# A change to a kernel

A Trainium2 kernel in raw Bass. Each change is traced through the code before it is run; then its result is given, and at the end why.

## The inputs

From the reference program:

~~~python
kernel_name = 'mk_rec_standalone_d1_rec_r8_69cc1f'
_drawn_inputs = setup_inputs
def setup_inputs(seed: int=0):
    np.random.seed(seed)
    _w = jnp.asarray
    def _rec_inputs():
        import jax
        import jax.numpy as jnp
        _rk = jax.random.key(seed)
        r_bottom_output = -0.000185639 + 0.999941 * jax.random.normal(jax.random.fold_in(_rk, 1), (2048, 27, 128), jnp.float32)
        r_bottom_mlp_output = -1.39393e-06 + 0.999914 * jax.random.normal(jax.random.fold_in(_rk, 2), (2048, 128), jnp.float32)
        return (r_bottom_output, r_bottom_mlp_output)
    r_bottom_output, r_bottom_mlp_output = _rec_inputs()
    def _L0_rec_setup():
        import jax, jax.numpy as jnp
        import numpy as np
        B, F, D = (4096, 27, 128)
        NUM_PAIRS = F * (F - 1) // 2
        NUM_INTER = D + NUM_PAIRS + 1
        MLP_SIZES = [1024, 1024, 512, 256]
        OUT_DIM = 1
        _TRIL_I, _TRIL_J = np.tril_indices(F, -1)
        def _interact(bottom_output, bottom_mlp_output):
            dots = jnp.einsum('bfd,bgd->bfg', bottom_output, bottom_output)
            pairs = dots[:, _TRIL_I, _TRIL_J]
            pad = jnp.zeros((bottom_mlp_output.shape[0], 1), bottom_mlp_output.dtype)
            return jnp.concatenate([bottom_mlp_output, pairs, pad], axis=1)
        key = jax.random.key(seed)
        ks = jax.random.split(key, 16)
        inp = {'bottom_output': jax.random.normal(ks[0], (B, F, D), jnp.float32), 'bottom_mlp_output': jax.random.normal(ks[1], (B, D), jnp.float32)}
        dims = [NUM_INTER] + MLP_SIZES
        k = 2
        for li in range(len(MLP_SIZES)):
            fan_in, fan_out = (dims[li], dims[li + 1])
            w = jax.random.normal(ks[k], (fan_out, fan_in), jnp.float32) / np.sqrt(fan_in)
            if li == 0:
                w = w.at[:, -1].set(0.0)
            inp[f'w{li}'] = w
            inp[f'b{li}'] = jnp.zeros((fan_out,), jnp.float32)
            k += 1
        inp['w_out'] = jax.random.normal(ks[k], (OUT_DIM, MLP_SIZES[-1]), jnp.float32) / np.sqrt(MLP_SIZES[-1])
        inp['b_out'] = jnp.zeros((OUT_DIM,), jnp.float32)
        return inp
    _L0_rec_all = _L0_rec_setup()
    _L0_rec_in = {k: v for k, v in _L0_rec_all.items() if k in ('w0', 'b0', 'w1', 'b1', 'w2', 'b2', 'w3', 'b3', 'w_out', 'b_out')}
    del _L0_rec_all
    return {'r_bottom_output': r_bottom_output, 'r_bottom_mlp_output': r_bottom_mlp_output, 'L0_rec_w0': _L0_rec_in['w0'], 'L0_rec_b0': _L0_rec_in['b0'], 'L0_rec_w1': _L0_rec_in['w1'], 'L0_rec_b1': _L0_rec_in['b1'], 'L0_rec_w2': _L0_rec_in['w2'], 'L0_rec_b2': _L0_rec_in['b2'], 'L0_rec_w3': _L0_rec_in['w3'], 'L0_rec_b3': _L0_rec_in['b3'], 'L0_rec_w_out': _L0_rec_in['w_out'], 'L0_rec_b_out': _L0_rec_in['b_out']}
def setup_inputs(seed=0):
    import zlib
    import numpy as np
    out = dict(_drawn_inputs(seed))
    spreads = {'L0_rec_b0': (0.0, 0.8),
     'L0_rec_b1': (0.0, 0.8),
     'L0_rec_b2': (0.0, 0.761),
     'L0_rec_b3': (0.0, 0.678)}
    factors = {}
    for name, (base, spread) in spreads.items():
        noise = np.random.default_rng([zlib.crc32(name.encode()), seed]).standard_normal(out[name].shape)
        drawn = base * np.exp(spread * noise) if base else spread * noise
        out[name] = jnp.asarray(drawn.astype(out[name].dtype))
    for name, factor in factors.items():
        out[name] = (out[name] * factor).astype(out[name].dtype)
    return out
~~~

## The kernel

This version passes the check below. Parts that the changes do not touch are left out, as marked.

~~~python
from contextlib import ExitStack
import concourse.bass as bass
from concourse import mybir
F32 = mybir.dt.float32
F32R = mybir.dt.float32r
ALU = mybir.AluOpType
ACT = mybir.ActivationFunctionType
BATCH, FEATS, DIM = 2048, 27, 128
PAIRS = FEATS * (FEATS - 1) // 2
LAYERS = [(DIM + PAIRS + 1, 1024), (1024, 1024), (1024, 512), (512, 256)]
P = 128
CHUNK = 256
CHUNKS = BATCH // CHUNK
GROUP = 4
RUN = CHUNK // GROUP
GROUP_ROWS = GROUP * FEATS
QUAD = 32
UNIT_GROUPS = 4
UNIT_COLS = UNIT_GROUPS * GROUP_ROWS
UNITS = RUN // UNIT_GROUPS
ROWS_RING = 4
K_TILES = [-(-k // P) for k, _ in LAYERS]
M_TILES = [m // P for _, m in LAYERS]
TILE0 = [sum(K_TILES[j] * M_TILES[j] for j in range(n)) for n in range(5)]
K_LAST = LAYERS[0][0] - 3 * P
W0_GROUPS = TILE0[1] // 4
W_GROUPS = TILE0[4] // 4 + 1
W0_ALL, SMALL, W1_ALL = list(range(W0_GROUPS)), [W0_GROUPS], list(range(9, 25))
W2_ALL, W3_ALL = list(range(25, 33)), list(range(33, 35))
ORDER = W0_ALL + SMALL + W1_ALL + W2_ALL + W3_ALL
BEFORE_CHUNK, LATE_WEIGHTS = ORDER.index(W1_ALL[0]), ORDER.index(W2_ALL[0])
FIRST_SLOT = [sum(M_TILES[:n]) for n in range(4)]
SLOTS = sum(M_TILES)
LAST_LAYER = [(0, 0, 3), (1, 0, 2), (0, 3, 4), (1, 2, 4)]
ACC_RING, TURN_RING, GRAM_RING = 2, 2, 2
GRAM_BANKS = 2
XT_RING, XT_LAG = 4, 2
assert ACC_RING + TURN_RING + GRAM_RING * GRAM_BANKS == 8 and SLOTS % ACC_RING == 0
HOOK, FIRST_HOOK = 9, 6
GATHER_AFTER, FIRST_UNIT, LATE_HOOK = 6, 12, 38
FULL_ROWS = 112
EARLY_SLOTS = 8
ACT_QUADS = 3
OUT_UNIT = 2
def groups_for(layer, m):
    first = ORDER.index([W0_ALL, W1_ALL, W2_ALL, W3_ALL][layer][0])
    return first + (m + 1) * K_TILES[layer] // 4
def slot_of(layer, m):
    return FIRST_SLOT[layer] + m
def pair_pieces():
    out = []
    for a in range(1, FEATS):
        q, b = a * (a - 1) // 2, 0
        while b < a:
            n = min(a - b, P - (q + b) % P)
            out.append((a, b, n, q + b))
            b += n
    return out
PIECES = pair_pieces()
PIECES_OF = [sum(q // P == t for _, _, _, q in PIECES) for t in range(3)]
def unit_steps(n):
    steps, g = [], n - XT_LAG
    if n < UNITS:
        steps.append(("turn", n))
    if g >= 1:
        steps.append(("sum", g - 1))
    if g >= 0:
        steps.append(("gram", g))
    if g == UNITS - 1:
        steps.append(("sum", g))
    return steps
def first_steps():
    steps = []
    for u in range(UNITS + XT_LAG):
        steps += unit_steps(u)
    steps.append(("mlp",))
    for n in range(BEFORE_CHUNK):
        steps.append(("weights", n))
        if n == GATHER_AFTER:
            steps.append(("gather",))
    return steps + [("pairs",)]
def first_hooks():
    places = [FIRST_UNIT + 2 * i for i in range(4)] + [FIRST_UNIT + 8 + 4 * i // 3 for i in range(UNITS + XT_LAG - 4)]
    hooks = [[] for _ in range(LATE_HOOK + W_GROUPS - LATE_WEIGHTS)]
    for n in range(BEFORE_CHUNK, LATE_WEIGHTS):
        hooks[n - BEFORE_CHUNK].append(("weights", n))
    for u, place in enumerate(places):
        hooks[place] += unit_steps(u)
    for n in range(LATE_WEIGHTS, W_GROUPS):
        hooks[LATE_HOOK + n - LATE_WEIGHTS].append(("weights", n))
    assert places[-1] < LATE_HOOK
    return hooks
def chunk_steps(gram, first=False):
    steps, done = [], 0
    hooks = first_hooks() if first else [unit_steps(u) for u in range(UNITS + XT_LAG)] if gram else []
# ... lines 96 to 118 left out
def dlrm_program(nc, x, x_mlp, w0, b0, w1, b1, w2, b2, w3, b3, w_out, b_out, y):
    weights = [w0, w1, w2, w3]
    biases = [b0, b1, b2, b3]
    with ExitStack() as ctx:
        def sb(name, shape, dt=F32):
            return ctx.enter_context(nc.sbuf_tensor(name, shape, dt))
        def sem(name):
            return ctx.enter_context(nc.semaphore(name))
        def shared(*specs):
            with ExitStack() as inner:
                return [inner.enter_context(nc.sbuf_tensor(n, s, F32)) for n, s in specs]
# ... lines 130 to 134 left out
        h_full = sb("h_full", [P, 2, CHUNK])
        h_a = sb("h_a", [P, 8, 2, CHUNK], F32R)
        early_rows, = shared(("early_rows", [P, EARLY_SLOTS, UNIT_GROUPS, DIM]))
        h_b = sb("h_b", [P, 8, 2, CHUNK], F32R)
        rows = sb("rows", [P, ROWS_RING, UNIT_GROUPS, DIM])
        mlp_rows = sb("mlp_rows", [P, 2, P])
        xt = sb("xt", [P, XT_RING, UNIT_GROUPS, 2, GROUP * QUAD], F32R)
        parts = sb("parts", [P, 2, 2, UNIT_GROUPS, QUAD])
        low_t = sb("low_t", [P, 2, UNIT_GROUPS, QUAD])
        grams = sb("grams", [P, FEATS, RUN])
        ident = sb("ident", [P, P])
        stage_small = sb("stage_small", [24, P])
        y_row = sb("y_row", [1, CHUNK])
# ... lines 148 to 150 left out
        acc = ctx.enter_context(nc.psum_tensor("acc", [P, ACC_RING, 512], F32))
        turned_ps = ctx.enter_context(nc.psum_tensor("turned_ps", [P, TURN_RING, 512], F32))
        gram_ps = ctx.enter_context(nc.psum_tensor("gram_ps", [P, GRAM_RING * GRAM_BANKS, 512], F32))
# ... lines 154 to 163 left out
        xt_zeroed = sem("xt_zeroed")
        parts_zeroed = sem("parts_zeroed")
        w_turned = sem("w_turned")
        w_hi_done = sem("w_hi_done")
        w_done = sem("w_done")
        turned = sem("turned")
        xt_hi_done = sem("xt_hi_done")
        xt_done = sem("xt_done")
        gram_done = sem("gram_done")
        parts_done = sem("parts_done")
        last_part_done = sem("last_part_done")
        low_turned = sem("low_turned")
        sum_done = sem("sum_done")
        grams_done = sem("grams_done")
        spilled = sem("spilled")
        gathered = [sem(f"gathered{t}") for t in range(3)]
# ... lines 180 to 200 left out
        blocks = nc.dram_tensor("blocks", (GROUP, FEATS, FEATS, RUN), F32).ap()
        pair_rows = blocks.rearrange("s f g r -> f g s r")
        def slot_count(c, slot):
            return c * SLOTS + slot + 1
        def acc_slot(slot):
            return acc[:, slot % ACC_RING, 0:CHUNK]
        mlp_bank = turned_ps[:, 0, 0:CHUNK]
        out_bank = turned_ps[0:1, OUT_UNIT % TURN_RING, 0:CHUNK]
        def in_tile(layer, k, part):
            kk = K_LAST if layer == 0 and k == 3 else P
            src = x0 if layer == 0 else h_b if layer == 2 else h_a
            return src[0:kk, k, part, :]
        def weight(part, layer, m, k):
            kk = K_LAST if layer == 0 and k == 3 else P
            t = TILE0[layer] + m * K_TILES[layer] + k
            return part[0:kk, t * P:(t + 1) * P]
        def weight_bank(n):
            return gram_ps[:, n % (GRAM_RING * GRAM_BANKS), :]
        def raw_rows(n):
            k = 512 if n == 0 else LAYERS[n][0]
            return w_raw[:, TILE0[n] * P:TILE0[n + 1] * P].rearrange("p (m k) -> p m k", k=k)
        def xt_part(u, h):
            return xt[:, u % XT_RING, :, h, :].rearrange("p j (s f) -> p j s f", s=GROUP)[:, :, :, 0:FEATS]
        def turned_cols(u):
            return turned_ps[:, u % TURN_RING, 0:UNIT_COLS].rearrange("p (j s f) -> p j s f", s=GROUP, f=FEATS)
        def quad_of(s):
            return slice(QUAD * s, QUAD * s + FEATS)
        def gram_found(u, s):
            b = u % GRAM_RING * GRAM_BANKS
            return gram_ps[quad_of(s), b:b + GRAM_BANKS, :].rearrange("p a (b h n) -> p h (a b) n", h=2, n=P)[
                :, :, :, QUAD * s:QUAD * s + FEATS]
        def gather_piece(engine, a, b, n, q):
            dst = pairs[q % P:q % P + n, q // P, :].rearrange("p (s r) -> p s r", s=GROUP)
            engine.dma_start(dst, pair_rows[a, b:b + n]).then_inc(gathered[q // P], 16)
        def early_rows_of(u):
            if u < EARLY_SLOTS:
                return early_rows[:, u]
            u -= EARLY_SLOTS
            return rows[:, u] if u < ROWS_RING else early_rows[:, u - ROWS_RING]
        def tile_of_group(g):
            return 4 * (g if g < W0_GROUPS else g - 1)
        def cols(ap):
            return ap.rearrange("p (s i) -> p s i", s=GROUP)
        def by_sample(ap):
            return ap.rearrange("p (i s) -> p s i", s=GROUP)
        block = ctx.enter_context(nc.Block())
        @block.sync
        def _(sp):
            def load_early(u):
                if u >= EARLY_SLOTS + ROWS_RING:
                    sp.wait_ge(turned, u - EARLY_SLOTS - ROWS_RING + 1)
                sp.dma_start(early_rows_of(u)[0:FULL_ROWS], x_full[0, u]).then_inc(early_loaded[u], 16)
            def load_rows(d, u):
                if isinstance(d, int) and d == 1 and u < ROWS_RING:
                    sp.wait_ge(turned, EARLY_SLOTS + u + 1)
                else:
                    sp.wait_ge(turned, d * UNITS + u + 1 - ROWS_RING)
                r = u % ROWS_RING
                sp.dma_start(rows[0:GROUP_ROWS, r], x_view[d, u]).then_inc(rows_loaded[r], 16)
            def load_weights(layer, w, m0, m1, loaded):
                sp.dma_start(raw_rows(layer)[:, m0:m1, :],
                             w.rearrange("(m p) k -> p m k", p=P)[:, m0:m1, :]).then_inc(loaded, 16)
            def spill(d):
                sp.wait_ge(grams_done, d * UNITS + UNITS)
                for s in range(GROUP):
                    sp.dma_start(blocks[s], grams[quad_of(s)]).then_inc(spilled, 16)
            def gather(d, pieces=PIECES):
                sp.wait_ge(spilled, (d + 1) * GROUP * 16)
                if isinstance(d, int) and d == 0:
                    sp.wait_ge(pairs_zeroed, 1)
                for piece in pieces:
                    gather_piece(sp, *piece)
            def load_mlp(d):
                sp.dma_start(mlp_rows[:, :, :], mlp_view[d]).then_inc(mlp_loaded, 16)
            def store_y(c):
                sp.wait_ge(out_drained, c + 1)
                sp.dma_start(y_view[c], y_row[:, :]).then_inc(y_stored, 16)
            def chunk(c):
                sp.wait_ge(mlp_turned, c + 1)
                load_mlp(c + 1)
                for u in range(ROWS_RING, UNITS):
                    load_rows(c + 1, u)
                    if u == 7 and not (isinstance(c, int) and c == 0):
                        store_y(c - 1)
                spill(c + 1)
                gather(c + 1)
                if not (isinstance(c, int) and c == CHUNKS - 2):
                    for u in range(ROWS_RING):
                        load_rows(c + 2, u)
# ... lines 290 to 292 left out
            for i in range(2):
                sp.dma_start(raw_rows(0)[:, 4 * i:4 * i + 4, 0:LAYERS[0][0]], w0_rows[:, 4 * i:4 * i + 4, :]).then_inc(w0_loaded[i], 16)
                load_early(10 + i)
            for u in range(12, UNITS):
# ... lines 297 to 299 left out
            for b, m in zip(biases + [w_out], M_TILES + [2]):
                src = b.rearrange("o (m p) -> (o m) p", p=P) if b is w_out else b.rearrange("(m p) -> m p", p=P)
                sp.dma_start(stage_small[r:r + m, :], src).then_inc(small_loaded, 16)
                r += m
            sp.dma_start(bout[:, :], b_out.rearrange("(o n) -> o n", o=1)).then_inc(small_loaded, 16)
            for i in range(3):
                load_weights(1, w1, 2 * i, 2 * i + 2, w1_loaded[i])
# ... lines 307 to 319 left out
            store_y(CHUNKS - 1)
            sp.wait_ge(y_stored, 16 * CHUNKS)
        @block.gpsimd
        def _(pool):
            nc.gpsimd.memset(ident[:], 0.0).then_inc(ident_ready, 1)
            pool.wait_ge(ident_ready, 1)
            nc.gpsimd.affine_select(out=ident[:], in_=ident[:], compare_op=ALU.not_equal, fill=1.0, base=0,
                                    pattern=[[-1, P]], channel_multiplier=1).then_inc(ident_ready, 1)
            nc.gpsimd.memset(pairs[:], 0.0).then_inc(pairs_zeroed, 1)
            def add_parts(d, u):
                n = d * UNITS + u + 1
                hh, hl = parts[:, u % 2, 0], parts[:, u % 2, 1]
                pool.wait_ge(parts_done, n)
                pool.wait_ge(last_part_done, n)
                nc.gpsimd.tensor_tensor(hh, hh, hl, ALU.add).then_inc(sum_done, 1)
                pool.wait_ge(sum_done, n)
                pool.wait_ge(low_turned, n)
                if not (isinstance(d, int) and d == 0) and u == 0:
                    pool.wait_ge(spilled, d * GROUP * 16)
                nc.gpsimd.tensor_tensor(
                    grams[:, :, u * UNIT_GROUPS:(u + 1) * UNIT_GROUPS].rearrange("p g j -> p j g"),
                    parts[:, u % 2, 0, :, 0:FEATS], low_t[:, u % 2, :, 0:FEATS], ALU.add).then_inc(grams_done, 1)
            def chunk(d):
                for u in range(UNITS):
                    add_parts(d, u)
            chunk(0)
            chunk(1)
            with pool.Fori(2, CHUNKS) as d:
                chunk(d)
        @block.tensor
        def _(pe):
            def turn_weights(n):
                g, bank, ring = ORDER[n], weight_bank(n), GRAM_RING * GRAM_BANKS
                if n == 0:
                    pe.wait_ge(parts_done, UNITS)
                    pe.wait_ge(last_part_done, UNITS)
                elif ring <= n < LATE_WEIGHTS:
                    pe.wait_ge(w_done, n + 1 - ring)
                elif n == LATE_WEIGHTS:
                    pe.wait_ge(parts_done, 2 * UNITS)
                    pe.wait_ge(last_part_done, 2 * UNITS)
                elif n >= LATE_WEIGHTS + ring:
                    pe.wait_ge(w_done, n + 1 - ring)
                if g == W0_GROUPS:
                    pe.wait_ge(small_loaded, 6 * 16)
                    last = nc.tensor.transpose(bank[:, 0:24], stage_small[0:24, :], ident[0:24, 0:24])
                    last.then_inc(w_turned, 1)
                    return
                if g < W0_GROUPS:
                    layer, m, part = 0, g, 0
                    if g % 4 == 0:
                        pe.wait_ge(w0_loaded[g // 4], 16)
                else:
                    row, part = (g - W0_GROUPS - 1) // 2, (g - W0_GROUPS - 1) % 2
                    if row < 8:
                        layer, m, loaded = 1, row, w1_loaded[row // 2]
                    elif row < 12:
                        layer, m, loaded = 2, row - 8, w2_loaded[(row - 8) // 2]
                    else:
                        layer, m, part, loaded = 3, g - W3_ALL[0], 0, w3_loaded
                    if part == 0:
                        pe.wait_ge(loaded, 16)
                src = raw_rows(layer)[:, m, :]
                for k in range(4):
                    kk = K_LAST if layer == 0 and k == 3 else P
                    at = (4 * part + k) * P
                    last = nc.tensor.transpose(bank[0:kk, k * P:(k + 1) * P], src[:, at:at + kk], ident[:])
                last.then_inc(w_turned, 1)
            def turn_rows(u, src):
                for j in range(UNIT_GROUPS):
                    last = nc.tensor.transpose(turned_ps[:, u % TURN_RING, j * GROUP_ROWS:(j + 1) * GROUP_ROWS],
                                               src[0:GROUP_ROWS, j, :], ident[0:GROUP_ROWS, 0:GROUP_ROWS])
                last.then_inc(turned, 1)
            def turn_early(u):
                pe.wait_ge(early_loaded[u], 16)
                if u >= TURN_RING:
                    pe.wait_ge(xt_done, u + 1 - TURN_RING)
                turn_rows(u, early_rows_of(u))
            def turn(d, u):
                r = u % ROWS_RING
                pe.wait_ge(rows_loaded[r], ((d - 1) * (UNITS // ROWS_RING) + u // ROWS_RING + 1) * 16)
                pe.wait_ge(xt_done, d * UNITS + u + 1 - TURN_RING)
                if u == 0:
                    pe.wait_ge(mlp_done, d)
                if u == OUT_UNIT and not (isinstance(d, int) and d < 2):
                    pe.wait_ge(out_drained, d - 1)
                turn_rows(u, rows[:, r])
            def gram(d, u):
                pe.wait_ge(xt_done, d * UNITS + u + 1)
                if isinstance(d, int) and d == 0 and u < GRAM_RING:
                    if u == 0:
                        pe.wait_ge(xt_zeroed, 1)
                else:
                    pe.wait_ge(parts_done, d * UNITS + u + 1 - GRAM_RING)
                    pe.wait_ge(last_part_done, d * UNITS + u + 1 - GRAM_RING)
                if isinstance(d, int) and d == 1 and u == 0:
                    pe.wait_ge(w_done, LATE_WEIGHTS)
                for j in range(UNIT_GROUPS):
                    at = j % 2 * 2 * P
                    last = nc.tensor.matmul(gram_ps[:, u % GRAM_RING * GRAM_BANKS + j // 2, at:at + 2 * P], xt[:, u % XT_RING, j, 0],
                                            xt[:, u % XT_RING, j].rearrange("p h n -> p (h n)"), start=True, stop=True)
                last.then_inc(gram_done, 1)
            def turn_mlp(d):
                pe.wait_ge(mlp_loaded, (d + 1) * 16)
                pe.wait_ge(xt_done, (d + 1) * UNITS)
                for t in range(2):
                    last = nc.tensor.transpose(mlp_bank[:, t * P:(t + 1) * P], mlp_rows[:, t, :], ident[:])
                last.then_inc(mlp_turned, 1)
            def products(c, layer, m, k0, k1):
                slot = slot_of(layer, m)
                if k0 == 0:
                    if isinstance(c, int) and c == 0:
                        pe.wait_ge(w_done, groups_for(layer, m))
                    if not (isinstance(c, int) and c == 0 and slot < ACC_RING):
                        pe.wait_ge(drained, slot_count(c, slot) - ACC_RING)
# ... lines 435 to 445 left out
                if k1 == K_TILES[layer]:
                    last.then_inc(filled, 1)
            def out_row(c):
                last_units = isinstance(c, int) and c >= CHUNKS - 2
                pe.wait_ge(xt_done, CHUNKS * UNITS if last_units else (c + 2) * UNITS + OUT_UNIT - TURN_RING + 1)
                pe.wait_ge(summed_done, c + 1)
                for part in range(2):
                    last = nc.tensor.matmul(out_bank, ones[:], h_a[:, 4, part, :], start=(part == 0), stop=(part == 1))
                last.then_inc(out_filled, 1)
            def chunk(c):
                ends = isinstance(c, int) and c == CHUNKS - 1
                for step in chunk_steps(not ends, isinstance(c, int) and c == 0):
                    if step[0] == "mm":
                        products(c, *step[1:])
                    elif step[0] == "turn":
                        turn(c + 1, step[1])
                    elif step[0] == "gram":
                        gram(c + 1, step[1])
                    elif step[0] == "weights":
                        turn_weights(step[1])
                    elif step[0] == "out" and not (isinstance(c, int) and c == 0):
                        out_row(c - 1)
                    elif step[0] == "mlp":
                        turn_mlp(c + 1)
            pe.wait_ge(ident_ready, 2)
            for step in first_steps():
                if step[0] == "turn":
                    turn_early(step[1])
                elif step[0] == "gram":
                    gram(0, step[1])
                elif step[0] == "weights":
                    turn_weights(step[1])
                elif step[0] == "mlp":
                    turn_mlp(0)
            chunk(0)
            with pe.Fori(1, CHUNKS - 1) as c:
                chunk(c)
            chunk(CHUNKS - 1)
            out_row(CHUNKS - 1)
        @block.scalar
        def _(act):
            def weights_hi(n):
                g, bank = ORDER[n], weight_bank(n)
                act.wait_ge(w_turned, n + 1)
                t = tile_of_group(g)
                if g == W0_GROUPS:
                    last = nc.scalar.activation(small_t[:], bank[:, 0:24], ACT.Copy)
                elif g < W0_GROUPS:
                    nc.scalar.activation(w_hi[:, t * P:(t + 3) * P], bank[:, 0:3 * P], ACT.Copy)
                    last = nc.scalar.activation(w_hi[0:K_LAST, (t + 3) * P:(t + 4) * P],
                                                bank[0:K_LAST, 3 * P:4 * P], ACT.Copy)
                else:
                    last = nc.scalar.activation(w_hi[:, t * P:(t + 4) * P], bank, ACT.Copy)
                last.then_inc(w_hi_done, 1)
            def turned_hi(d, u):
                act.wait_ge(turned, d * UNITS + u + 1)
                if not (isinstance(d, int) and d == 0 and u < XT_RING):
                    act.wait_ge(gram_done, d * UNITS + u + 1 - XT_RING)
                nc.scalar.activation(xt_part(u, 0), turned_cols(u), ACT.Copy).then_inc(xt_hi_done, 1)
            def gram_parts(d, u):
                act.wait_ge(gram_done, d * UNITS + u + 1)
                if not (isinstance(d, int) and d == 0 and u < 2):
                    act.wait_ge(grams_done, d * UNITS + u - 1)
                else:
                    act.wait_ge(parts_zeroed, 1)
                for s in range(ACT_QUADS):
                    last = nc.scalar.activation(parts[quad_of(s), u % 2, :, :, 0:FEATS], gram_found(u, s), ACT.Copy)
                last.then_inc(parts_done, 1)
            def drain(c, layer, m):
                slot = slot_of(layer, m)
                act.wait_ge(filled, slot_count(c, slot))
                if isinstance(c, int) and c == 0 and slot == 0:
                    act.wait_ge(w_hi_done, BEFORE_CHUNK)
                if not (isinstance(c, int) and c == 0 and slot < 2):
                    act.wait_ge(split_done, slot_count(c, slot) - 2)
                nc.scalar.activation(h_full[:, slot % 2, :], acc_slot(slot), ACT.Relu,
                                     bias=small_t[:, slot:slot + 1]).then_inc(drained, 1)
            def mlp_hi(d):
                act.wait_ge(mlp_turned, d + 1)
                nc.scalar.activation(cols(x0[:, 0, 0, :]), by_sample(mlp_bank), ACT.Copy).then_inc(mlp_hi_done, 1)
            def pairs_hi(d):
                for t in range(3):
                    act.wait_ge(gathered[t], (d + 1) * 16 * PIECES_OF[t])
                    nc.scalar.activation(x0[:, 1 + t, 0, :], pairs[:, t, :], ACT.Copy).then_inc(pairs_hi_done, 1)
            def out_row(c):
                act.wait_ge(out_filled, c + 1)
                if not (isinstance(c, int) and c == 0):
                    act.wait_ge(y_stored, c * 16)
                nc.scalar.activation(by_sample(y_row[:, :]), cols(out_bank), ACT.Identity,
                                     bias=bout[:, :]).then_inc(out_drained, 1)
            def chunk(c):
                ends = isinstance(c, int) and c == CHUNKS - 1
                for step in chunk_steps(not ends, isinstance(c, int) and c == 0):
                    if step[0] == "mm":
                        _, layer, m, _, k1 = step
                        if k1 == K_TILES[layer]:
                            drain(c, layer, m)
                    elif step[0] == "turn":
                        turned_hi(c + 1, step[1])
                    elif step[0] == "gram":
                        gram_parts(c + 1, step[1])
                    elif step[0] == "weights":
                        weights_hi(step[1])
                    elif step[0] == "mlp":
                        mlp_hi(c + 1)
                    elif step[0] == "pairs":
                        pairs_hi(c + 1)
                    elif step[0] == "out" and not (isinstance(c, int) and c == 0):
                        out_row(c - 1)
            for step in first_steps():
                if step[0] == "turn":
                    turned_hi(0, step[1])
                elif step[0] == "gram":
                    gram_parts(0, step[1])
                elif step[0] == "gather":
                    act.wait_ge(spilled, GROUP * 16)
                    act.wait_ge(pairs_zeroed, 1)
                    for piece in [piece for i, piece in enumerate(PIECES) if i % 7 in (1, 3, 5)]:
                        gather_piece(nc.scalar, *piece)
                elif step[0] == "weights":
# ... lines 566 to 576 left out
        def _(dve):
            def weights_lo(n):
                g, bank = ORDER[n], weight_bank(n)
                dve.wait_ge(w_hi_done, n + 1)
                t = tile_of_group(g)
                if g == W0_GROUPS:
                    last = nc.vector.tensor_scalar(ones[:], ident[:, 0:1], 0.0, 1.0, ALU.mult, ALU.add)
                elif g < W0_GROUPS:
                    a, b = t * P, (t + 3) * P
                    nc.vector.tensor_tensor(w_lo[:, a:b], bank[:, 0:3 * P], w_hi[:, a:b].bitcast(F32), ALU.subtract)
                    a, b = b, b + P
                    last = nc.vector.tensor_tensor(w_lo[0:K_LAST, a:b], bank[0:K_LAST, 3 * P:4 * P],
                                                   w_hi[0:K_LAST, a:b].bitcast(F32), ALU.subtract)
                else:
                    a, b = t * P, (t + 4) * P
                    last = nc.vector.tensor_tensor(w_lo[:, a:b], bank, w_hi[:, a:b].bitcast(F32), ALU.subtract)
                last.then_inc(w_done, 1)
            def turned_lo(d, u):
                dve.wait_ge(xt_hi_done, d * UNITS + u + 1)
                nc.vector.tensor_tensor(xt_part(u, 1), turned_cols(u), xt_part(u, 0).bitcast(F32),
                                        ALU.subtract).then_inc(xt_done, 1)
            def last_part(d, u):
                dve.wait_ge(gram_done, d * UNITS + u + 1)
                if not (isinstance(d, int) and d == 0 and u < 2):
                    dve.wait_ge(grams_done, d * UNITS + u - 1)
                else:
                    dve.wait_ge(parts_zeroed, 1)
                for s in range(ACT_QUADS, GROUP):
                    last = nc.vector.tensor_copy(parts[quad_of(s), u % 2, :, :, 0:FEATS], gram_found(u, s))
                last.then_inc(last_part_done, 1)
            def turn_low(d, u):
                n = d * UNITS + u + 1
                dve.wait_ge(parts_done, n)
                dve.wait_ge(last_part_done, n)
                if not (isinstance(d, int) and d == 0 and u < 2):
                    dve.wait_ge(grams_done, n - 2)
                if u == 0 and not (isinstance(d, int) and d < 2):
                    dve.wait_ge(summed_done, d - 1)
                nc.vector.transpose(low_t[:, u % 2].rearrange("p j g -> p (j g)"),
                                    parts[:, u % 2, 1].rearrange("p j g -> p (j g)")).then_inc(low_turned, 1)
            def split(c, layer, m):
                slot, h = slot_of(layer, m), h_b if layer == 1 else h_a
                full, high, low = h_full[:, slot % 2, :], h[:, m, 0, :], h[:, m, 1, :]
                dve.wait_ge(drained, slot_count(c, slot))
                nc.vector.tensor_copy(high, full).then_inc(high_done, 1)
                dve.wait_ge(high_done, c * FIRST_SLOT[3] + slot + 1)
                nc.vector.tensor_tensor(low, full, high.bitcast(F32), ALU.subtract).then_inc(split_done, 1)
            def weigh(c, m):
                slot = slot_of(3, m)
                weighted = low_t.rearrange("p r j g -> p (r j g)")
                full, w = h_full[:, slot % 2, :], small_t[:, SLOTS + m:SLOTS + m + 1]
                dve.wait_ge(drained, slot_count(c, slot))
                if m == 0:
                    ends = isinstance(c, int) and c == CHUNKS - 1
                    dve.wait_ge(grams_done, (c + (1 if ends else 2)) * UNITS)
                    nc.vector.tensor_scalar(weighted, full, w, None, ALU.mult).then_inc(split_done, 1)
                    return
                dve.wait_ge(split_done, slot_count(c, slot) - 1)
                nc.vector.scalar_tensor_tensor(weighted, full, w, weighted, ALU.mult,
                                               ALU.add).then_inc(split_done, 1)
                dve.wait_ge(split_done, slot_count(c, slot))
                nc.vector.tensor_copy(h_a[:, 4, 0, :], weighted).then_inc(summed_hi_done, 1)
                dve.wait_ge(summed_hi_done, c + 1)
                nc.vector.tensor_tensor(h_a[:, 4, 1, :], weighted, h_a[:, 4, 0, :].bitcast(F32),
                                        ALU.subtract).then_inc(summed_done, 1)
            def mlp_lo(d):
                dve.wait_ge(mlp_hi_done, d + 1)
                nc.vector.tensor_tensor(cols(x0[:, 0, 1, :]), by_sample(mlp_bank), cols(x0[:, 0, 0, :].bitcast(F32)),
                                        ALU.subtract).then_inc(mlp_done, 1)
            def pairs_lo(d):
                for t in range(3):
                    dve.wait_ge(pairs_hi_done, d * 3 + t + 1)
                    nc.vector.tensor_tensor(x0[:, 1 + t, 1, :], pairs[:, t, :], x0[:, 1 + t, 0, :].bitcast(F32),
                                            ALU.subtract).then_inc(pairs_done, 1)
            def chunk(c):
                ends = isinstance(c, int) and c == CHUNKS - 1
                for step in chunk_steps(not ends, isinstance(c, int) and c == 0):
                    if step[0] == "mm":
                        _, layer, m, _, k1 = step
                        if k1 == K_TILES[layer]:
                            if layer < 3:
                                split(c, layer, m)
                            else:
                                weigh(c, m)
                    elif step[0] == "turn":
                        turned_lo(c + 1, step[1])
                    elif step[0] == "gram":
                        last_part(c + 1, step[1])
                    elif step[0] == "sum":
                        turn_low(c + 1, step[1])
                    elif step[0] == "weights":
                        weights_lo(step[1])
                    elif step[0] == "mlp":
                        mlp_lo(c + 1)
                    elif step[0] == "pairs":
                        pairs_lo(c + 1)
            nc.vector.memset(xt[:].bitcast(F32).rearrange("p r j h (s f) -> p (r j h s) f", f=QUAD)[:, :, FEATS:],
                             0.0).then_inc(xt_zeroed, 1)
            nc.vector.memset(parts[:], 0.0).then_inc(parts_zeroed, 1)
            for step in first_steps():
                if step[0] == "turn":
                    turned_lo(0, step[1])
                elif step[0] == "gram":
                    last_part(0, step[1])
                elif step[0] == "sum":
                    turn_low(0, step[1])
                elif step[0] == "weights":
                    weights_lo(step[1])
                elif step[0] == "mlp":
                    mlp_lo(0)
                elif step[0] == "pairs":
                    pairs_lo(0)
            chunk(0)
            with dve.Fori(1, CHUNKS - 1) as c:
                chunk(c)
            chunk(CHUNKS - 1)
_INS = ['r_bottom_output', 'r_bottom_mlp_output', 'L0_rec_w0', 'L0_rec_b0', 'L0_rec_w1', 'L0_rec_b1', 'L0_rec_w2',
        'L0_rec_b2', 'L0_rec_w3', 'L0_rec_b3', 'L0_rec_w_out', 'L0_rec_b_out']
_OUTS = [((2048, 1), 'float32')]
def kernel(**inputs):
# ... lines 697 to 702 left out
    for name in _INS:
        a = _np.ascontiguousarray(inputs[name])
        arrays[f"in_{name}_dram"] = a
        args.append(nc.dram_tensor(f"in_{name}_dram", a.shape, _mybir.dt.from_np(a.dtype), kind="ExternalInput").ap())
    for i, (shape, dtype) in enumerate(_OUTS):
        dt = _mybir.dt.from_np(_np.dtype(dtype))
        args.append(nc.dram_tensor(f"out_{i}_dram", shape, dt, kind="ExternalOutput").ap())
# ... lines 710 to 713 left out
~~~

## The check

Each version is built for the chip and then run in the instruction-level simulator with its race detector on. The run must end, and the outputs must be finite and agree with the reference within bounds. A version can fail by a data race, a semaphore race, a deadlock, NaN or inf, wrong values, a read of memory that it has not written, or a refusal by the build. The simulator fills memory that was never written with NaN and refuses most reads of bytes that still belong to an earlier tile. The race detector takes semaphore waits and drains, with what follows from them, as order. Queue order serves between TensorE's matmuls and transposes, except in the row-tile case below; on another engine it does not order a compute instruction's write after an earlier compute instruction's read, whatever the distance. It also counts as data races, when nothing orders them, two engines on one PSUM bank and 32-partition quadrant, reads included; two matmuls from different row tiles of one tiling mode into one bank and quadrant; and two Pool instructions in which different Q7 cores both read or both write the same 16 partitions, the cores being counted from each operand's start partition. A wait on an engine's compute instruction covers its earlier compute instructions. Most reads of SBUF or PSUM bytes last written under another tensor's name are refused, padding included.

## Change 1, to the kernel above

~~~diff
--- before.py
+++ after.py
@@ -40,7 +40,8 @@
 GATHER_AFTER, FIRST_UNIT, LATE_HOOK = 6, 12, 38
 FULL_ROWS = 112
 EARLY_SLOTS = 8
-ACT_QUADS = 3
+EARLY_XT = 2 * XT_RING
+ACT_QUADS, EARLY_BY_ACT = 3, 1
 OUT_UNIT = 2
 def groups_for(layer, m):
     first = ORDER.index([W0_ALL, W1_ALL, W2_ALL, W3_ALL][layer][0])
@@ -72,7 +73,10 @@
 def first_steps():
     steps = []
     for u in range(UNITS + XT_LAG):
-        steps += unit_steps(u)
+        if u < UNITS:
+            steps.append(("turn", u))
+        if u >= XT_LAG:
+            steps.append(("early", u - XT_LAG))
     steps.append(("mlp",))
     for n in range(BEFORE_CHUNK):
         steps.append(("weights", n))
@@ -138,6 +142,7 @@
         h_b = sb("h_b", [P, 8, 2, CHUNK], F32R)
         rows = sb("rows", [P, ROWS_RING, UNIT_GROUPS, DIM])
         mlp_rows = sb("mlp_rows", [P, 2, P])
+        xt_full, = shared(("xt_full", [P, EARLY_XT, UNIT_GROUPS, GROUP * QUAD]))
         xt = sb("xt", [P, XT_RING, UNIT_GROUPS, 2, GROUP * QUAD], F32R)
         parts = sb("parts", [P, 2, 2, UNIT_GROUPS, QUAD])
         low_t = sb("low_t", [P, 2, UNIT_GROUPS, QUAD])
@@ -170,6 +175,7 @@
         xt_hi_done = sem("xt_hi_done")
         xt_done = sem("xt_done")
         gram_done = sem("gram_done")
+        early_moved = sem("early_moved")
         parts_done = sem("parts_done")
         last_part_done = sem("last_part_done")
         low_turned = sem("low_turned")
@@ -221,6 +227,13 @@
             return w_raw[:, TILE0[n] * P:TILE0[n + 1] * P].rearrange("p (m k) -> p m k", k=k)
         def xt_part(u, h):
             return xt[:, u % XT_RING, :, h, :].rearrange("p j (s f) -> p j s f", s=GROUP)[:, :, :, 0:FEATS]
+        def early_xt(u):
+            return xt_full[:, u % EARLY_XT].rearrange("p j (s f) -> p j s f", s=GROUP)[:, :, :, 0:FEATS]
+        def early_gram(u, s):
+            found = gram_ps[quad_of(s), u % (GRAM_RING * GRAM_BANKS), 0:UNIT_COLS].rearrange("p (j n) -> p j n", j=UNIT_GROUPS)
+            return found[:, :, FEATS * s:FEATS * (s + 1)]
+        def gram_place(u, s):
+            return grams[quad_of(s), :, u * UNIT_GROUPS:(u + 1) * UNIT_GROUPS].rearrange("p g j -> p j g")
         def turned_cols(u):
             return turned_ps[:, u % TURN_RING, 0:UNIT_COLS].rearrange("p (j s f) -> p j s f", s=GROUP, f=FEATS)
         def quad_of(s):
@@ -262,6 +275,8 @@
                              w.rearrange("(m p) k -> p m k", p=P)[:, m0:m1, :]).then_inc(loaded, 16)
             def spill(d):
                 sp.wait_ge(grams_done, d * UNITS + UNITS)
+                if isinstance(d, int) and d == 0:
+                    sp.wait_ge(early_moved, UNITS)
                 for s in range(GROUP):
                     sp.dma_start(blocks[s], grams[quad_of(s)]).then_inc(spilled, 16)
             def gather(d, pieces=PIECES):
@@ -327,14 +342,14 @@
                                     pattern=[[-1, P]], channel_multiplier=1).then_inc(ident_ready, 1)
             nc.gpsimd.memset(pairs[:], 0.0).then_inc(pairs_zeroed, 1)
             def add_parts(d, u):
-                n = d * UNITS + u + 1
+                n = (d - 1) * UNITS + u + 1
                 hh, hl = parts[:, u % 2, 0], parts[:, u % 2, 1]
                 pool.wait_ge(parts_done, n)
                 pool.wait_ge(last_part_done, n)
                 nc.gpsimd.tensor_tensor(hh, hh, hl, ALU.add).then_inc(sum_done, 1)
                 pool.wait_ge(sum_done, n)
                 pool.wait_ge(low_turned, n)
-                if not (isinstance(d, int) and d == 0) and u == 0:
+                if u == 0:
                     pool.wait_ge(spilled, d * GROUP * 16)
                 nc.gpsimd.tensor_tensor(
                     grams[:, :, u * UNIT_GROUPS:(u + 1) * UNIT_GROUPS].rearrange("p g j -> p j g"),
@@ -342,7 +357,6 @@
             def chunk(d):
                 for u in range(UNITS):
                     add_parts(d, u)
-            chunk(0)
             chunk(1)
             with pool.Fori(2, CHUNKS) as d:
                 chunk(d)
@@ -351,13 +365,13 @@
             def turn_weights(n):
                 g, bank, ring = ORDER[n], weight_bank(n), GRAM_RING * GRAM_BANKS
                 if n == 0:
-                    pe.wait_ge(parts_done, UNITS)
-                    pe.wait_ge(last_part_done, UNITS)
+                    pe.wait_ge(early_moved, UNITS)
+                    pe.wait_ge(grams_done, UNITS)
                 elif ring <= n < LATE_WEIGHTS:
                     pe.wait_ge(w_done, n + 1 - ring)
                 elif n == LATE_WEIGHTS:
-                    pe.wait_ge(parts_done, 2 * UNITS)
-                    pe.wait_ge(last_part_done, 2 * UNITS)
+                    pe.wait_ge(parts_done, UNITS)
+                    pe.wait_ge(last_part_done, UNITS)
                 elif n >= LATE_WEIGHTS + ring:
                     pe.wait_ge(w_done, n + 1 - ring)
                 if g == W0_GROUPS:
@@ -404,16 +418,26 @@
                 if u == OUT_UNIT and not (isinstance(d, int) and d < 2):
                     pe.wait_ge(out_drained, d - 1)
                 turn_rows(u, rows[:, r])
+            def gram_early(u):
+                pe.wait_ge(xt_done, u + 1)
+                if u == 0:
+                    pe.wait_ge(xt_zeroed, 1)
+                ring = GRAM_RING * GRAM_BANKS
+                if u >= ring:
+                    pe.wait_ge(early_moved, u + 1 - ring)
+                    pe.wait_ge(grams_done, u + 1 - ring)
+                for j in range(UNIT_GROUPS):
+                    last = nc.tensor.matmul(gram_ps[:, u % ring, j * GROUP_ROWS:(j + 1) * GROUP_ROWS],
+                                            xt_full[:, u % EARLY_XT, j, :], early_xt(u)[:, j], start=True, stop=True)
+                last.then_inc(gram_done, 1)
             def gram(d, u):
                 pe.wait_ge(xt_done, d * UNITS + u + 1)
-                if isinstance(d, int) and d == 0 and u < GRAM_RING:
+                if isinstance(d, int) and d == 1 and u < GRAM_RING:
                     if u == 0:
-                        pe.wait_ge(xt_zeroed, 1)
+                        pe.wait_ge(w_done, LATE_WEIGHTS)
                 else:
-                    pe.wait_ge(parts_done, d * UNITS + u + 1 - GRAM_RING)
-                    pe.wait_ge(last_part_done, d * UNITS + u + 1 - GRAM_RING)
-                if isinstance(d, int) and d == 1 and u == 0:
-                    pe.wait_ge(w_done, LATE_WEIGHTS)
+                    pe.wait_ge(parts_done, (d - 1) * UNITS + u + 1 - GRAM_RING)
+                    pe.wait_ge(last_part_done, (d - 1) * UNITS + u + 1 - GRAM_RING)
                 for j in range(UNIT_GROUPS):
                     at = j % 2 * 2 * P
                     last = nc.tensor.matmul(gram_ps[:, u % GRAM_RING * GRAM_BANKS + j // 2, at:at + 2 * P], xt[:, u % XT_RING, j, 0],
@@ -471,8 +495,8 @@
             for step in first_steps():
                 if step[0] == "turn":
                     turn_early(step[1])
-                elif step[0] == "gram":
-                    gram(0, step[1])
+                elif step[0] == "early":
+                    gram_early(step[1])
                 elif step[0] == "weights":
                     turn_weights(step[1])
                 elif step[0] == "mlp":
@@ -497,17 +521,26 @@
                 else:
                     last = nc.scalar.activation(w_hi[:, t * P:(t + 4) * P], bank, ACT.Copy)
                 last.then_inc(w_hi_done, 1)
+            def early_copy(u):
+                act.wait_ge(turned, u + 1)
+                if u >= EARLY_XT:
+                    act.wait_ge(gram_done, u + 1 - EARLY_XT)
+                nc.scalar.activation(early_xt(u), turned_cols(u), ACT.Copy).then_inc(xt_done, 1)
+            def early_move(u):
+                act.wait_ge(gram_done, u + 1)
+                for s in range(EARLY_BY_ACT):
+                    last = nc.scalar.activation(gram_place(u, s), early_gram(u, s), ACT.Copy)
+                last.then_inc(early_moved, 1)
             def turned_hi(d, u):
                 act.wait_ge(turned, d * UNITS + u + 1)
-                if not (isinstance(d, int) and d == 0 and u < XT_RING):
-                    act.wait_ge(gram_done, d * UNITS + u + 1 - XT_RING)
+                act.wait_ge(gram_done, d * UNITS + u + 1 - XT_RING)
                 nc.scalar.activation(xt_part(u, 0), turned_cols(u), ACT.Copy).then_inc(xt_hi_done, 1)
             def gram_parts(d, u):
                 act.wait_ge(gram_done, d * UNITS + u + 1)
-                if not (isinstance(d, int) and d == 0 and u < 2):
+                if isinstance(d, int) and d == 1 and u < 2:
+                    act.wait_ge(parts_zeroed, 1)
+                else:
                     act.wait_ge(grams_done, d * UNITS + u - 1)
-                else:
-                    act.wait_ge(parts_zeroed, 1)
                 for s in range(ACT_QUADS):
                     last = nc.scalar.activation(parts[quad_of(s), u % 2, :, :, 0:FEATS], gram_found(u, s), ACT.Copy)
                 last.then_inc(parts_done, 1)
@@ -554,9 +587,9 @@
                         out_row(c - 1)
             for step in first_steps():
                 if step[0] == "turn":
-                    turned_hi(0, step[1])
-                elif step[0] == "gram":
-                    gram_parts(0, step[1])
+                    early_copy(step[1])
+                elif step[0] == "early":
+                    early_move(step[1])
                 elif step[0] == "gather":
                     act.wait_ge(spilled, GROUP * 16)
                     act.wait_ge(pairs_zeroed, 1)
@@ -592,24 +625,29 @@
                     last = nc.vector.tensor_tensor(w_lo[:, a:b], bank, w_hi[:, a:b].bitcast(F32), ALU.subtract)
                 last.then_inc(w_done, 1)
             def turned_lo(d, u):
-                dve.wait_ge(xt_hi_done, d * UNITS + u + 1)
+                dve.wait_ge(xt_hi_done, (d - 1) * UNITS + u + 1)
                 nc.vector.tensor_tensor(xt_part(u, 1), turned_cols(u), xt_part(u, 0).bitcast(F32),
                                         ALU.subtract).then_inc(xt_done, 1)
+            def early_rest(u):
+                dve.wait_ge(gram_done, u + 1)
+                for s in range(EARLY_BY_ACT, GROUP):
+                    last = nc.vector.tensor_copy(gram_place(u, s), early_gram(u, s))
+                last.then_inc(grams_done, 1)
             def last_part(d, u):
                 dve.wait_ge(gram_done, d * UNITS + u + 1)
-                if not (isinstance(d, int) and d == 0 and u < 2):
+                if isinstance(d, int) and d == 1 and u < 2:
+                    dve.wait_ge(parts_zeroed, 1)
+                else:
                     dve.wait_ge(grams_done, d * UNITS + u - 1)
-                else:
-                    dve.wait_ge(parts_zeroed, 1)
                 for s in range(ACT_QUADS, GROUP):
                     last = nc.vector.tensor_copy(parts[quad_of(s), u % 2, :, :, 0:FEATS], gram_found(u, s))
                 last.then_inc(last_part_done, 1)
             def turn_low(d, u):
-                n = d * UNITS + u + 1
+                n = (d - 1) * UNITS + u + 1
                 dve.wait_ge(parts_done, n)
                 dve.wait_ge(last_part_done, n)
-                if not (isinstance(d, int) and d == 0 and u < 2):
-                    dve.wait_ge(grams_done, n - 2)
+                if not (isinstance(d, int) and d == 1 and u < 2):
+                    dve.wait_ge(grams_done, d * UNITS + u - 1)
                 if u == 0 and not (isinstance(d, int) and d < 2):
                     dve.wait_ge(summed_done, d - 1)
                 nc.vector.transpose(low_t[:, u % 2].rearrange("p j g -> p (j g)"),
@@ -674,12 +712,8 @@
                              0.0).then_inc(xt_zeroed, 1)
             nc.vector.memset(parts[:], 0.0).then_inc(parts_zeroed, 1)
             for step in first_steps():
-                if step[0] == "turn":
-                    turned_lo(0, step[1])
-                elif step[0] == "gram":
-                    last_part(0, step[1])
-                elif step[0] == "sum":
-                    turn_low(0, step[1])
+                if step[0] == "early":
+                    early_rest(step[1])
                 elif step[0] == "weights":
                     weights_lo(step[1])
                 elif step[0] == "mlp":
~~~

### Trace

1. The hunks, in order.
   - Constants: `EARLY_XT = 8` and `EARLY_BY_ACT = 1`.
   - `first_steps`: "gram" and "sum" give way to "early", two units behind "turn".
   - `xt_full` is taken with `shared`, just before `xt`.
   - New semaphore `early_moved`.
   - Helpers `early_xt`, `early_gram`, `gram_place`.
   - `spill(0)` also waits on `early_moved`.
   - Pool: counts shift by one chunk and `chunk(0)` goes.
   - PE: `turn_weights` waits change, `gram_early` is added, `gram` is rebased to d = 1.
   - ACT: `early_copy` and `early_move` are added; the waits of `turned_hi` and `gram_parts` are rebased.
   - DVE: `early_rest` is added, the rest is rebased, and the first-steps loop changes. The two memsets before that loop stay as they were.

2. Space. `xt_full` is 8·4·128·4 = 16384 B per partition. `shared` enters the tensor in an inner ExitStack and leaves it, so the next allocation can take the place. `xt` is 4·4·2·128·4 = 16384 B, so the two names overlie, as `early_rows` and `h_b` do by the same device (both 16384 B). No growth follows. Slot r of `xt` covers slots 2r and 2r+1 of `xt_full`.

3. Turn to copy. `turn_early(u)` waits for `xt_done >= u-1` from u = 2, and `early_copy(u)` raises `xt_done` once per unit.
   - u = 0, 1: no wait, banks 0 and 1 of `turned_ps`.
   - u = 7: needs 6, so unit 5 is out of that bank.
   - u = 15: needs 14.
   
   ACT waits for `turned >= u+1`. From u = 8 it also waits for `gram_done >= u-7`, so unit 0's matmuls are finished before slot 0 is rewritten. Only ACT reads `turned_ps` here, so no second reader enters the bank. This ring is ordered.

4. `gram_early` output. Four matmuls write columns 0, 108, 216 and 324, up to 432 of 512, in bank `u % 4`. Each has start and stop, and none accumulates onto another; clearing the bank's written bits leaves data in place, as the Trainium skill's PSUM page says. The moving operand is `[128, 4, 27]`, 108 columns, and the stationary one is `[128, 128]`. Both are F32 in SBUF and the output is F32 in PSUM. From u = 4 the wait is `early_moved >= u-3` and `grams_done >= u-3`: u = 4 needs unit 0 out by both engines, u = 15 needs unit 11. No bank conflict with PE.

5. The two moves. ACT takes quadrant 0 and DVE quadrants 1 to 3, from partitions 32s to 32s+26, into `grams` at the same partitions. The PSUM page lets two engines work in different quadrants of one bank. `early_gram` picks columns 27s to 27s+26 of each 108, which matches the sample-major order of `early_xt`. Values would be right: row f of sample s against columns g of sample s. `spill(0)` waits for `grams_done >= 16` and `early_moved >= 16`, so both writers are covered.

6. Could counters with a new incrementer race? `grams_done` comes from DVE for 1..16 and from Pool afterwards. Pool's first `grams` addition waits for `spilled >= 64`, which follows `spill(0)`, which follows count 16. `xt_done` comes from ACT for 1..16 and from DVE afterwards; `turned_lo(1,0)` waits for `xt_hi_done >= 1`, which ACT raises after its early copies on the strict FIFO, and `turned_hi(1,0)` waits for `gram_done >= 13`. `turn(1,0)` needs `xt_done >= 15` and `mlp_done >= 1`, and `turn_mlp(0)` before it needs `xt_done >= 16`. So the sixteenth ACT increment is settled before the first DVE one.

7. Handover of the overlaid bytes to `xt`. `turned_hi(1,u)` waits for `gram_done >= 13+u`:
   - u = 0 overwrites slots 0, 1 (units 8, 9; needs 10).
   - u = 2 overwrites slots 4, 5 (units 12, 13; needs 14, has 15).
   - u = 3 overwrites slots 6, 7 (unit 15; needs 16, has 16).
   
   The write side is safe.

8. Who writes the bytes that `gram_early` reads? The stationary operand is `xt_full[:, u % EARLY_XT, j, :]`, all 128 columns. `early_copy` writes only `early_xt(u)`, which ends in `[:, :, :, 0:FEATS]`, so columns 0 to 26 of each 32. Columns 27 to 31, 59 to 63, 91 to 95 and 123 to 127 remain. The only printed line that touches them is `nc.vector.memset(xt[:].bitcast(F32).rearrange(...)[:, :, FEATS:], 0.0).then_inc(xt_zeroed, 1)`. The addresses agree, since both tensors repeat blocks of 32 words, and `pe.wait_ge(xt_zeroed, 1)` at u = 0 orders the read after the write.

9. Does the order suffice? The memset writes under the name `xt`; the matmul reads under `xt_full`. The check states that most reads of bytes last written under another tensor's name are refused, padding included. Were the overlay absent, those columns would be unwritten under `xt_full`, which fails too. At u = 0, j = 0 the first early matmul therefore loads 20 columns per partition that no `xt_full` write covers. The moving operand `early_xt(u)[:, j]` avoids the padding; the stationary one does not. Nothing in between rewrites those columns, so the fault stands on every schedule.

10. Remaining places. The Pool, `turn_low` and `gram_parts` offsets agree: for d = 1, u = 2, `grams_done >= 17` means Pool's first unit of chunk 1, as the parts ring of two needs. `gram(1,0)` waits for `w_done >= LATE_WEIGHTS`, and the weights at `n == LATE_WEIGHTS` wait for `parts_done >= 16`, the end of chunk 1's grams. `weigh(0,0)` waits for `grams_done >= 32`, still reached. `chunk_steps` is partly left out, but the diff leaves it alone. No cycle shows among the first steps: on PE "early" u waits only on earlier copies and moves and, at u = 0, on `xt_zeroed`, and its moves wait for its own matmuls.

11. Weighing. Ring waits, quadrants, counters and the handover close. The padding of the stationary operand does not: its zeros were stored under `xt` and are read under `xt_full`, at the very first early matmul, before any later effect could appear. The forecast is a refused read of bytes that belong to another tensor.

Verdict before the run: it reads memory that it has not written, or goes out of bounds (chance of passing: 6 in 100).

### Result

The version read memory that it had not written, or went out of bounds.

~~~text
RuntimeError: Attempt to read data for sbuf tensor xt_full (id: 17) accessed memory that's potentially conflicting with
  - xt (line 128, 
~~~

## Trying a fix

Steps 8 and 9 already found this fault. The message, cut after "line 128,", names `xt_full` (id: 17) as the tensor read and `xt` as the conflicting one: `gram_early` loads padding columns that only the `xt` memset wrote. Each name has to get its own zeros while it is in use.

~~~diff
--- before.py
+++ after.py
@@ -436,4 +436,5 @@
                     if u == 0:
                         pe.wait_ge(w_done, LATE_WEIGHTS)
+                        pe.wait_ge(xt_zeroed, 2)
                 else:
                     pe.wait_ge(parts_done, (d - 1) * UNITS + u + 1 - GRAM_RING)
@@ -709,5 +710,5 @@
                     elif step[0] == "pairs":
                         pairs_lo(c + 1)
-            nc.vector.memset(xt[:].bitcast(F32).rearrange("p r j h (s f) -> p (r j h s) f", f=QUAD)[:, :, FEATS:],
+            nc.vector.memset(xt_full[:].rearrange("p v j (s f) -> p (v j s) f", f=QUAD)[:, :, FEATS:],
                              0.0).then_inc(xt_zeroed, 1)
             nc.vector.memset(parts[:], 0.0).then_inc(parts_zeroed, 1)
@@ -715,4 +716,7 @@
                 if step[0] == "early":
                     early_rest(step[1])
+                    if step[1] == UNITS - 1:
+                        nc.vector.memset(xt[:].bitcast(F32).rearrange("p r j h (s f) -> p (r j h s) f", f=QUAD)[:, :, FEATS:],
+                                         0.0).then_inc(xt_zeroed, 1)
                 elif step[0] == "weights":
                     weights_lo(step[1])
~~~

The first memset gives `xt_full` its own zeros. The second follows `early_rest(15)`, hence `gram_done >= 16`, so no early matmul still reads them, and `gram(1, 0)` waits for `xt_zeroed >= 2` before reading `xt`. ACT's copies touch only the other columns. No space is added, and the second increment follows the wait for 1. The remaining risk is a fault that the early refusal hid, in the rebased counts or left-out lines. Chance of passing: 85 in 100.

The patched version passed the check.

The run confirms that the check accepts own-name zeros for `xt_full` and `xt`; the patched version was not run on a chip. Only the check is quieted: the second memset stores the zeros that already stand in those bytes, and the early products do not change. The price is one more DVE memset and a wait before `gram(1, 0)`. No run tested `pe.wait_ge(xt_zeroed, 2)` alone. By the check's rule that a wait on an engine's compute instruction covers its earlier compute instructions, `gram(1, 0)` is ordered after the second memset even without it, since `pe.wait_ge(w_done, LATE_WEIGHTS)` waits for DVE work issued after that memset.

## Why change 1 failed

The deciding rule is the check's: most reads of bytes last written under another tensor's name are refused, padding included, and this matmul's read of its stationary operand is one of them. In the kernel before the change the same memset was safe because the matmuls read `xt` itself.

By the code only the checker objects: the addresses agree, the zeros are in place, `xt_zeroed` orders them, and the output rows from padding columns are never read.

The trace in hindsight. The forecast was right. Steps 8 and 9 decided it, and they hold. The recounts hold too: 8·4·128·4 = 16384, `gram_done >= 13` for `turned_hi(1,0)`, `spilled >= 64`, `grams_done >= 32` in `weigh(0,0)`. The patched version keeps the moves, rings and counters of steps 3 to 7 and passed the same check, which settles those doubts for the simulator.

To carry over. When a new tensor is overlaid on an old one, check over each operand's full extent, padding included, that the last write to its bytes before the read was made under that operand's own name; a memset through the other name does not count in this check, even at equal addresses.
